# A change to a kernel

A Trainium2 kernel in raw Bass. Each change is traced through the code before it is run; then its result is given, and at the end why.

## The inputs

The reference program's inputs, by name, type and shape:

~~~text
x: float32 [8, 128, 512]
ctx_4096: float32 [8, 128, 512]
pos_BxS2: int32 [8, 128]
mask_BxSxS2_ik0: int32 [8, 128, 128]
g_xattn: float32 [1]
g_ffn: float32 [1]
L0_xattn_Wq: float32 [512, 4096]
L0_xattn_Wk: float32 [512, 1024]
L0_xattn_Wv: float32 [512, 1024]
L0_xattn_Wo: float32 [4096, 512]
L0_ffn_w12: float32 [1024, 512]
L0_ffn_b12: float32 [1024]
L0_ffn_w3: float32 [512, 512]
L0_ffn_b3: float32 [512]
~~~

## The kernel

This version passes the check below. Parts that the changes do not touch are left out, as marked.

~~~python
import concourse.bass as bass
import numpy as np
from concourse import mybir
from contextlib import ExitStack
F32 = mybir.dt.float32
F32R = mybir.dt.float32r
I32 = mybir.dt.int32
ALU = mybir.AluOpType
ACT = mybir.ActivationFunctionType
B, S, E = 8, 128, 512
H, KVH, D = 32, 8, 128
GH = H // KVH
# ... lines 13 to 23 left out
UNITS = 2 * KVH
# ... lines 25 to 29 left out
CHUNKS = 16 + 8 * KVH
# ... lines 31 to 61 left out
def build(nc, x, ctx, pos, mask, g_x, g_f, Wq, Wk, Wv, Wo, w12, b12, w3, b3, out):
    table = nc.inline_tensor(rope_table(), "rope_table")
    table = table.ap() if hasattr(table, "ap") else table
    k_dram = nc.dram_tensor("k_scratch", [UNITS * 128, HB * 2 * S], F32, kind="Internal").ap()
    s_dram = nc.dram_tensor("s_scratch", [4 * 128, GH * S], F32, kind="Internal").ap()
    p_dram = nc.dram_tensor("p_scratch", [4 * 128, GH * S], F32, kind="Internal").ap()
    v_dram = nc.dram_tensor("v_scratch", [2 * KVH * 2 * 128, HB * D], F32, kind="Internal").ap()
# ... lines 69 to 80 left out
    with es:
# ... lines 82 to 84 left out
        wq_hi, wq_lo = place("wq_hi", [128, GH, KT * 128], F32R), place("wq_lo", [128, GH, KT * 128], F32R)
        wo_hi, wo_lo = place("wo_hi", [128, GH, E], F32R), place("wo_lo", [128, GH, E], F32R)
        raw = place("raw", [128, RAW, 512], F32)
        rope = place("rope", [128, 2, TOK], F32)
        mfill = place("mfill", [128, B, S], F32)
        q32 = place("q32", [128, 2, GH, HT], F32)
        q_hi, q_lo = place("q_hi", [128, 2, GH, S], F32R), place("q_lo", [128, 2, GH, S], F32R)
        k_parts = place("k_parts", [128, 2, HB, 2 * S], F32R)
# ... lines 93 to 95 left out
        prob = place("prob", [128, 2, GH, S], F32)
        pT_hi, pT_lo = place("pT_hi", [128, 2, GH, S], F32R), place("pT_lo", [128, 2, GH, S], F32R)
        o_hi, o_lo = place("o_hi", [128, 2, GH, S], F32R), place("o_lo", [128, 2, GH, S], F32R)
# ... lines 99 to 104 left out
        p32 = place("p32", [128, 2, GH * S], F32)
# ... lines 106 to 109 left out
        mask_raw = place("mask_raw", [128, B, S], I32, at["prob"])
        vs_hi = place("vs_hi", [128, 4, 512], F32R, at["q32"])
        vs_lo = place("vs_lo", [128, 4, 512], F32R, at["q32"] + 8192)
        wo1_hi = place("wo1_hi", [128, GH, E], F32R, at["cT_hi"])
        wo1_lo = place("wo1_lo", [128, GH, E], F32R, at["cT_hi"] + 8192)
# ... lines 115 to 120 left out
        ks_parts = place("ks_parts", [128, 2, HB, 2 * S], F32R, at["o_hi"])
# ... lines 122 to 125 left out
        p_blk = place("p_blk", [128, 2, GH * S], F32, at["k32"])
        s_blk = place("s_blk", [128, 2, GH * S], F32, at["cT_lo"])
        s32 = place("s32", [128, 2, GH * S], F32, at["cT_lo"] + 4096)
        mfill2 = place("mfill2", [128, B, S], F32, at["cT_lo"] + 8192)
# ... lines 130 to 133 left out
        rrow = [small[:, 16:20], small[:, 20:24]]
# ... lines 135 to 148 left out
        s_parts = s_banks[:, :].rearrange("p (h two k) -> p h two k", h=GH, two=2)
        up_bank = [f_bank[0][:, :], f_bank[1][:, :], s_banks[:, 0:512], s_banks[:, 512:1024]]
        v_bank = [t_bank, pv_bank]
        def sems(*names):
            return (sem(n) for n in names)
# ... lines 154 to 167 left out
        pos_loaded, mask_loaded, gate_loaded, bias_loaded, bias3_loaded = sems("pos_loaded", "mask_loaded", "gate_loaded", "bias_loaded", "bias3_loaded")
        out_stored = sem("out_stored")
        ident_zero, ident_done = sems("ident_zero", "ident_done")
        dve_small, act_small = sems("dve_small", "act_small")
        dve_go = sem("dve_go")
        dve_st, dve_newton, dve_shift = sems("dve_st", "dve_newton", "dve_shift")
        act_xn = sem("act_xn")
        pe_tile, act_tile, dve_tile = sems("pe_tile", "act_tile", "dve_tile")
        act_whi, pool_wlo, dve_wlo = sems("act_whi", "pool_wlo", "dve_wlo")
        pe_kq, dve_rot, pool_rope = sems("pe_kq", "dve_rot", "pool_rope")
        act_khi, pool_klo = sems("act_khi", "pool_klo")
# ... lines 179 to 185 stand in the diff
        pe_out, dve_acc = sems("pe_out", "dve_acc")
        dve_ftile, act_fhi, pool_flo = sems("dve_ftile", "act_fhi", "pool_flo")
        pe_up, act_silu, dve_gate, act_ghi, dve_glo = sems("pe_up", "act_silu", "dve_gate", "act_ghi", "dve_glo")
        dve_b3, pe_down, dve_out = sems("dve_b3", "pe_down", "dve_out")
# ... lines 190 to 194 left out
        def n_of(gg, c, k):
            return 16 * gg + 2 * c + k
        def unit(c, k, d):
            return (2 * c + k + d) // 2, (2 * c + k + d) % 2
        def u(n):
            return n // 16, n // 2 % 8, n % 2
        def on_pe(n):
            return n < HEAD_T or n >= 4 * UNITS - TAIL_T
        def turned(n):
            return ST0 <= n < ST1
# ... lines 205 to 214 left out
        def by_q_block(ap):
            return ap.rearrange("p (i h r) -> p i h r", i=4, h=GH)
# ... lines 217 to 266 left out
        def wq_src(group, h):
            return Wq[:, bass.ds(group * (GH * D) + h * D, D)].rearrange("(t p) c -> p t c", p=128)
        def wo_src(group, h):
            return Wo[bass.ds(group * (GH * D) + h * D, D), :]
        def pair_chunks(gg, c):
            p = 8 * gg + c if isinstance(gg, int) else None
            r, odd, G1 = c % 4, (c // 4 + 1) % 2, 2 * gg + c // 4 + 1
            last = p is not None and G1 >= KVH
            def wq_chunk(G, h):
                return 16 + 8 * G + h + 1, h, 16 * (2 + G + 1), wq_parts(h), (pe_kq, KBLOCKS + 8 * G - 4 + h + 1)
            def wo_chunk(G, h):
                return 16 + 8 * G + 4 + h + 1, 4 + h, 16 * (2 + G + 1), wo_parts(odd, h), (dve_acc, 8 * (G - 1) + 2)
            if last:
                return []
            if r == 0:
                return ([wq_chunk(G1, 0)] if p == 0 else []) + [wq_chunk(G1, 1), wq_chunk(G1, 2)]
            if r == 1:
                return [wq_chunk(G1, 3), wo_chunk(G1, 0)]
            if r == 2:
                return [wo_chunk(G1, 1), wo_chunk(G1, 2)]
            return [wo_chunk(G1, 3)] + ([] if p is not None and G1 + 1 >= KVH else [wq_chunk(G1 + 1, 0)])
# ... lines 288 to 322 left out
        def _(sp):
# ... lines 324 to 350 left out
            v_rows = v_dram.rearrange("(h g t p) c -> h g t p c", h=2, g=KVH, t=2)
# ... lines 352 to 362 left out
            def load_v(half, group):
                for t, part in enumerate((v_hi, v_lo)):
                    sp.dma_start(f32(part[:, half].rearrange("p b d -> p (b d)")),
                                 v_dram[bass.ds(group * 256 + (2 * half * KVH + t) * 128, 128), :]).then_inc(v_loaded[half], 16)
            kk = vi = 0
            for i, blk in enumerate(STAGE):
# ... lines 369 to 374 left out
                elif blk[0] == "V":
# ... lines 376 to 390 left out
            def load_chunk(o, G):
                sp.wait_ge(pool_wlo, pool_split(16 + 8 * (G - 1) + o))
                dst = raw[:, o, :]
                if o < 4:
                    dst = dst.rearrange("p (t c) -> p t c", t=KT)
                sp.dma_start(dst, wq_src(G, o) if o < 4 else wo_src(G, o - 4)).then_inc(raw_loaded[o], 16)
            def next_unit(half, G):
                sp.wait_ge(pe_score, 8 * (G - 1) + 4 * half + 4)
                load_k(half, G)
                sp.wait_ge(pe_pv, 8 * (G - 1) + 4 * half + 4)
                load_v(half, G)
            def store_p(gg, c, k):
                n = n_of(gg, c, k)
# ... lines 404 to 406 left out
            def load_p(gg, c, k):
                n = n_of(gg, c, k)
# ... lines 409 to 415 left out
            def next_k(half, G):
                sp.wait_ge(pe_score, 8 * (G - 1) + 4 * half + 4)
                load_k(half, G)
            def next_v(half, G):
                sp.wait_ge(pe_pv, 8 * (G - 1) + 4 * half + 4)
                load_v(half, G)
            def store_s(n):
                k, slot = n % 2, n % 4
                sp.wait_ge(dve_sblk, n + 1 - ST0)
                sp.dma_start(s_dram[slot * 128:(slot + 1) * 128, :], s_blk[:, k, :]).then_inc(s_stored[k], 16)
            def load_s(n):
                k, slot, m = n % 2, n % 4, (n - ST0) // 2
                sp.wait_ge(s_stored[k], 16 * (m + 1))
                if m:
# ... lines 430 to 458 stand in the diff
                load_chunk(o, 1)
            load_chunk(0, 2)
# ... lines 461 to 471 left out
            def ffn_load(t):
# ... lines 473 to 476 left out
                elif t == RAW:
# ... lines 478 to 488 left out
            next_v(0, KVH - 1)
            ffn_load(4)
            next_k(1, KVH - 1)
            ffn_load(5)
            next_v(1, KVH - 1)
# ... lines 494 to 512 left out
        def _(pe):
# ... lines 514 to 524 left out
            def tile(what, b):
# ... lines 526 to 531 left out
                elif what == "x":
# ... lines 533 to 555 left out
            def v_block(vi):
                b, j = vi % 8, vi // 8
                tk = slice(b * S, (b + 1) * S)
# ... lines 559 to 567 left out
            def q_block(gg, e, r=None):
                bank = (e if r is None else r) % 2
                r = KBLOCKS + 16 * gg + e if r is None else r
                if isinstance(gg, int) and 16 * gg + e < 8:
                    s = WQ_CHUNK[e % 4]
                else:
                    s = 16 * gg + 16 + 8 * (e // 8) + e % 4
                pe.wait_ge(act_whi, s + 1)
                pe.wait_ge(pool_wlo, pool_split(s))
                pe.wait_ge(dve_rot, r - 1)
                hi, lo = wq_parts(e % 4)
                half = (e // 4) % 2
                tk = slice(half * HT, (half + 1) * HT)
                for k in range(KT):
                    w = slice(k * 128, (k + 1) * 128)
                    mm = three(f_bank[bank][:, :], (hi[:, w], lo[:, w]), (xT_hi[:, k, tk], xT_lo[:, k, tk]), k == 0, k == KT - 1)
                mm.then_inc(pe_kq, 1)
# ... lines 585 to 599 left out
            for i, blk in enumerate(STAGE[:-1]):
# ... lines 601 to 605 left out
                elif blk[0] == "V":
                    v_block(vi)
                    vi += 1
                else:
                    if blk[1] == 0:
                        tiles_done(tile_of("x", 7))
                    q_block(0, blk[1], r)
# ... lines 613 to 615 left out
            def scores(gg, c, k):
                n = n_of(gg, c, k)
# ... lines 618 to 622 left out
                if turned(n):
# ... lines 624 to 627 left out
                    three(s_banks[:, 512 * k:512 * k + 512], (k_parts[:, half, b, 0:S], k_parts[:, half, b, S:2 * S]),
# ... lines 629 to 632 left out
                elif n >= 1:
                    pe.wait_ge(dve_mask, n)
                for h in range(GH):
                    nc.tensor.matmul(s_banks[:, 256 * h:256 * (h + 1)], q_hi[:, k, h, :], k_parts[:, half, b, :], start=True, stop=False)
                    mm = nc.tensor.matmul(s_banks[:, 256 * h:256 * h + 128], q_lo[:, k, h, :], k_parts[:, half, b, 0:128], start=False, stop=True)
# ... lines 638 to 644 stand in the diff
                    pe.wait_ge(act_pThi, n)
                    pe.wait_ge(dve_pTlo, turn_of(n) - 1)
                transpose4(t_bank, lambda h: prob[:, k, h, :]).then_inc(pe_pT, 1)
            def pv(gg, c, k):
                n = n_of(gg, c, k)
# ... lines 650 to 662 left out
            def out_proj(gg, c, k):
                n = n_of(gg, c, k)
                s = 16 * gg + 16 + 8 * (c // 4) + GH + 3
                pe.wait_ge(act_ohi, n + 1)
                pe.wait_ge(dve_olo, n + 1)
                pe.wait_ge(act_whi, s + 1)
                pe.wait_ge(pool_wlo, pool_split(s))
                bank = bank_of_out(gg, c, k)
                if bank is not o_bank[k]:
                    pe.wait_ge(dve_rot, ROTS - 1 + k)
                elif isinstance(gg, int) and 8 * gg + c == PAIRS - 1:
                    pe.wait_ge(dve_acc, n - 1)
                else:
                    pe.wait_ge(dve_acc, n + 1)
                for h in range(GH):
                    mm = three(bank[:, :], (o_hi[:, k, h, :], o_lo[:, k, h, :]), wo_parts((c // 4) % 2, h), h == 0, h == GH - 1)
# ... lines 679 to 687 stand in the diff
            scores(0, 0, 1)
            prob_transpose(0, 0, 0)
            q_block(0, 6)
            pv(0, 0, 0)
            q_block(0, 7)
            scores(0, 1, 0)
            prob_transpose(0, 0, 1)
            q_block(0, 8)
            scores(0, 1, 1)
            pv(0, 0, 1)
# ... lines 698 to 704 stand in the diff
                pe.wait_ge(act_xn, B + b + 1)
                if b < 2:
                    pe.wait_ge(dve_mask, 8 * KVH)
                elif b < 4:
                    tiles_done(H_T + b - 2)
                elif b == 4:
                    pe.wait_ge(act_pThi, 8 * KVH)
                    pe.wait_ge(dve_pTlo, HEAD_T + TAIL_T)
                elif b == 5:
                    pe.wait_ge(act_ohi, 8 * KVH)
                    pe.wait_ge(dve_olo, 8 * KVH)
                else:
                    pe.wait_ge(dve_acc, 8 * KVH + b - 5)
                transpose4(h_bank(b), lambda k: xnorm2[:, b % 4, k * 128:(k + 1) * 128]).then_inc(pe_tile, 1)
            def up(half, m):
# ... lines 720 to 724 left out
                elif i == 0:
                    pe.wait_ge(dve_acc, 8 * KVH)
# ... lines 727 to 735 left out
            def down(half, b):
# ... lines 737 to 746 left out
                for m in range(4):
                    ts = slice(b * 128, (b + 1) * 128)
# ... lines 749 to 778 stand in the diff
            out_proj(3, 3, 0)
            pv(3, 4, 0)
            out_proj(3, 3, 1)
# ... lines 782 to 784 left out
            out_proj(3, 4, 0)
# ... lines 786 to 788 left out
            out_proj(3, 4, 1)
# ... lines 790 to 792 left out
            out_proj(3, 5, 0)
# ... lines 794 to 796 left out
            out_proj(3, 5, 1)
            prob_transpose(3, 7, 0)
            pv(3, 6, 1)
            out_proj(3, 6, 0)
            prob_transpose(3, 7, 1)
            pv(3, 7, 0)
            out_proj(3, 6, 1)
# ... lines 804 to 806 left out
            out_proj(3, 7, 0)
            h_tile(2)
            h_tile(3)
            out_proj(3, 7, 1)
# ... lines 811 to 831 left out
        def _(act):
            act.dma_start(pos_raw[:, :], pos.rearrange("b s -> s b"), allow_slow_non_contiguous=True).then_inc(pos_loaded, 16)
            def hi(dst, src, s):
                nc.scalar.activation(dst, src, ACT.Copy).then_inc(s, 1)
# ... lines 836 to 843 left out
            def first_chunk(s):
# ... lines 845 to 847 left out
                elif s in WQ_CHUNK:
                    act.wait_ge(pe_v, 8)
                elif s >= 20:
                    act.wait_ge(pe_v, 16)
                hi(first_dst(s)[0], raw[:, s % RAW, :], act_whi)
            def split_chunk(done, slot, loaded, dst, free):
                act.wait_ge(raw_loaded[slot], loaded)
                act.wait_ge(*free)
                hi(dst[0], raw[:, slot, :], act_whi)
            def k_hi_copy(kk):
# ... lines 858 to 860 left out
                hi(ks_parts[:, kk % 2, :, 0:S], k4(k32[:, kk % 2]), act_khi)
# ... lines 862 to 869 left out
            def normalise(dst, b):
                nc.scalar.activation(dst, resid[:, b, :], ACT.Identity, bias=shift[:, b:b + 1], scale=rstd[:, b:b + 1]).then_inc(act_xn, 1)
# ... lines 872 to 877 left out
            def q_hi_copy(gg, c, k):
                n = n_of(gg, c, k)
                b = 2 * (c % 2) + k
                if isinstance(n, int) and n < 2:
                    act.wait_ge(pool_rope, ROT_ORDER.index(("Q", 3)) + 1)
                else:
                    act.wait_ge(pool_rope, KBLOCKS + 16 * gg + 4 * (c // 2) + 4)
                if isinstance(n, int) and n < 2:
                    act.wait_ge(pe_kq, ROT_ORDER.index(("K", 6 + n, 1)) + 1)
                else:
                    act.wait_ge(pe_score, n - 1)
                hi(q_hi[:, k], q32[:, (c // 2) % 2, :, b * S:(b + 1) * S], act_qhi)
            def exps(gg, c, k):
                n = n_of(gg, c, k)
                act.wait_ge(dve_mask, n + 1)
                for h in range(GH):
# ... lines 894 to 899 stand in the diff
                    act.wait_ge(pe_pT, turn_of(n))
                else:
# ... lines 902 to 908 left out
            def o_hi_copy(gg, c, k):
                n = n_of(gg, c, k)
                act.wait_ge(pe_pv, n + 1)
                if isinstance(n, int) and n < 2:
                    act.wait_ge(k_stored[0], 16 * KBLOCKS // 2)
                    act.wait_ge(k_stored[1], 16 * KBLOCKS // 2)
                else:
                    act.wait_ge(pe_out, n - 1)
                hi(o_hi[:, k], k4(pv_bank[:, :]), act_ohi)
# ... lines 918 to 925 left out
            for i, blk in enumerate(STAGE):
# ... lines 927 to 931 left out
                if i == 34:
                    q_hi_copy(0, 0, 0)
                if i == 35:
                    q_hi_copy(0, 0, 1)
# ... lines 936 to 947 left out
                    nc.scalar.activation(small[:, 24:26], graw, ACT.Tanh).then_inc(act_small, 1)
            def ffn_hi(t):
# ... lines 950 to 959 stand in the diff
                act.wait_ge(pe_kq, ROT_ORDER.index(("K", KVH - 1, 1)) + 1)
# ... lines 961 to 979 stand in the diff
            q_hi_copy(0, 2, 1)
            pT_hi_copy(0, 1, 0)
            for n in range(4, 52):
                step(n)
            def h_norm(b):
# ... lines 985 to 987 left out
                nc.scalar.activation(xnorm2[:, b % 4, :].rearrange("p (k i a) -> p i k a", k=4, i=4), resid[:, b, :].rearrange("p (i k a) -> p i k a", i=4, k=4),
                                     ACT.Identity, bias=shift[:, b:b + 1], scale=rstd[:, b:b + 1]).then_inc(act_xn, 1)
# ... lines 990 to 1001 left out
            def gated_hi(i):
                a_hi = wo_hi if i < 4 else act1_hi
                act.wait_ge(dve_gate, i + 1)
                if i == 0:
                    act.wait_ge(pe_out, 8 * (KVH - 1))
# ... lines 1007 to 1013 stand in the diff
            q_hi_copy(3, 3, 1)
            o_hi_copy(3, 1, 0)
            pT_hi_copy(3, 2, 0)
# ... lines 1017 to 1026 stand in the diff
            o_hi_copy(3, 2, 1)
# ... lines 1028 to 1066 stand in the diff
            pT_hi_copy(3, 7, 1)
            h_norm(0)
            h_norm(1)
# ... lines 1070 to 1072 left out
            o_hi_copy(3, 7, 1)
# ... lines 1074 to 1106 left out
        def _(pool):
# ... lines 1108 to 1121 left out
            def split_chunk(done, slot, loaded, dst, free):
                pool.wait_ge(act_whi, done)
                minus(dst[1], raw[:, slot, :], f32(dst[0]), pool_wlo)
            def add_k(r, kk):
# ... lines 1126 to 1131 left out
                if turned(8 * group + 4 * half):
                    dst, c, s = apart(dst), together(c), together(s)
                nc.gpsimd.tensor_tensor(dst, c, s, ALU.add).then_inc(pool_rope, 1)
            def k_lo_split(kk):
                pool.wait_ge(act_khi, kk + 1)
                minus(ks_parts[:, kk % 2, :, S:2 * S], k4(k32[:, kk % 2]), f32(ks_parts[:, kk % 2, :, 0:S]), pool_klo)
            def add_q(gg, e, r=None):
                ts = (e if r is None else r) % 2
                pool.wait_ge(dve_rot, (KBLOCKS + 16 * gg + e if r is None else r) + 1)
                if isinstance(gg, int) and 16 * gg + e < 8:
                    pool.wait_ge(pe_tile, tile_of("ctx", 7) + 1)
                    pool.wait_ge(v_stored[e % 4], v_stores(e % 4, 16))
                else:
                    pool.wait_ge(act_qhi, 16 * gg + 4 * (e // 4) - 4)
                    pool.wait_ge(pool_qlo, 16 * gg + 4 * (e // 4) - 4)
                dst, c, s = q32[:, (e // 4) % 2, e % 4, :], t_cos[:, ts, :], t_sin[:, ts, :]
                if turned(16 * gg + 4 * (e // 4)):
                    dst, c, s = apart(dst), together(c), together(s)
                nc.gpsimd.tensor_tensor(dst, c, s, ALU.add).then_inc(pool_rope, 1)
            def q_lo_split(gg, c, k):
# ... lines 1152 to 1160 stand in the diff
                nc.gpsimd.tensor_tensor(heads_by_q_block(pT_lo[:, k]), by_q_block(p32[:, k]), heads_by_q_block(f32(pT_hi[:, k])),
                                        ALU.subtract).then_inc(pool_pTlo, 1)
            for b in range(6):
# ... lines 1164 to 1168 left out
            kk = r = 0
            for i, blk in enumerate(STAGE):
                if i == 34:
# ... lines 1172 to 1178 stand in the diff
                if blk[0] == "K":
                    add_k(r, kk)
                    r += 1
                elif blk[0] == "Q":
                    add_q(0, blk[1], r)
                    r += 1
                for s in SPLITS_AT.get(i, []):
# ... lines 1186 to 1259 stand in the diff
            ffn_lo(10)
            ffn_lo(11)
        @block.vector
        def _(dve):
            dve.sem_inc(dve_acc, 2)
            dve.wait_ge(pos_loaded, 16)
            nc.vector.tensor_scalar(posf, pos_raw[:, :], 0.0, float(MAX_POS), ALU.is_lt, ALU.mult).then_inc(dve_small, 1)
# ... lines 1267 to 1280 left out
            def inv_std_begin(b0, b1, done):
                v, y = var[:, b0:b1], rstd[:, b0:b1]
                newton_op(nc.vector.tensor_scalar(v, mv[:, b0:b1, 1], EPS, None, ALU.add), done + 1)
                newton_op(nc.vector.tensor_scalar(y.bitcast(I32), v.bitcast(I32), -0.5, float(0x5F3759DF), ALU.mult, ALU.add), done + 2)
            def newton_step(b0, b1, done, step):
                v, y, t = var[:, b0:b1], rstd[:, b0:b1], newton[:, b0:b1]
                done += 2 + 3 * step
                newton_op(nc.vector.scalar_tensor_tensor(out=t, in0=y, scalar=-0.5, in1=y, op0=ALU.mult, op1=ALU.mult), done + 1)
                newton_op(nc.vector.tensor_tensor(t, t, v, ALU.mult), done + 2)
                newton_op(nc.vector.scalar_tensor_tensor(out=y, in0=t, scalar=1.5, in1=y, op0=ALU.add, op1=ALU.mult), done + 3)
# ... lines 1291 to 1294 left out
            def shifts(b0, b1):
                nc.vector.scalar_tensor_tensor(out=shift[:, b0:b1], in0=mv[:, b0:b1, 0], scalar=-1.0, in1=rstd[:, b0:b1],
                                               op0=ALU.mult, op1=ALU.mult).then_inc(dve_shift, 1)
# ... lines 1298 to 1306 left out
            def times(dst, a, b_, scaled):
                if scaled:
                    return nc.vector.scalar_tensor_tensor(out=dst, in0=a, scalar=SCORE_SCALE, in1=b_, op0=ALU.mult, op1=ALU.mult)
                return nc.vector.tensor_tensor(dst, a, b_, ALU.mult)
            def rot_cos(r, ts, half, scaled, fixed):
# ... lines 1312 to 1316 left out
                elif fixed and r == 2:
# ... lines 1318 to 1323 left out
            def cos_q(gg, e):
                rot_cos(KBLOCKS + 16 * gg + e, e % 2, (e // 4) % 2, False, False)
            def sin_q(e):
                rot_sin(e % 2, (e // 4) % 2, False)
# ... lines 1328 to 1342 left out
            for i, blk in enumerate(STAGE[:-1]):
# ... lines 1344 to 1366 left out
                if i == 14:
                    dve.wait_ge(mask_loaded, 16)
                    nc.vector.tensor_scalar(mfill[:, :, :], mask_raw[:, :, :], 0.0, MASKED, ALU.is_equal, ALU.mult).then_inc(dve_small, 1)
            def prob_free(n):
                if HEAD_T <= n < HEAD_T + 2:
                    dve.wait_ge(pe_pT, n - 1)
                elif n - 2 >= 4 * UNITS - TAIL_T:
                    dve.wait_ge(pe_pT, turn_of(n - 2))
                elif n >= HEAD_T:
                    dve.wait_ge(dve_pblk, n - 1 - HEAD_T)
            def score_blocks(gg, c, k):
                n = n_of(gg, c, k)
# ... lines 1379 to 1381 left out
                nc.vector.transpose(s_blk[:, k, :].rearrange("p (i h a) -> p i h a", i=4, h=GH),
                                    s_banks[:, 512 * k:512 * k + 512].rearrange("p (h i b) -> p i h b", h=GH, i=4)).then_inc(dve_sblk, 1)
            def mask_turned(gg, c, k):
                n = n_of(gg, c, k)
                dve.wait_ge(s_loaded[k], 16 * ((n - ST0) // 2 + 1))
                prob_free(n)
                if n == ST0:
                    dve.wait_ge(act_mask2, 1)
                scores = s32[:, k, :].rearrange("p (j h a) -> p h j a", j=4, h=GH)
                fill = mfill2[:, n % B, :].rearrange("p (j a) -> p j a", j=4)
                for h in range(GH):
                    op = nc.vector.tensor_tensor_reduce(prob[:, k, h, :].rearrange("p (j a) -> p j a", j=4), scores[:, h], fill, 1.0, HUGE,
                                                        ALU.add, ALU.min, nmin[k][:, h:h + 1])
                op.then_inc(dve_mask, 1)
            def mask_first(gg, c, k):
                n = n_of(gg, c, k)
# ... lines 1398 to 1402 left out
                nc.vector.tensor_tensor(prob[:, k], s_parts[:, :, 1, :], mfill[:, b, :].unsqueeze(1).to_broadcast([128, GH, S]),
                                        ALU.add).then_inc(dve_masked, 1)
            def mask_rest(gg, c, k):
                n = n_of(gg, c, k)
                dve.wait_ge(dve_masked, masked_turn(n))
                dve.sem_inc(dve_go, 1)
                for h in range(GH):
                    op = nc.vector.tensor_tensor_reduce(prob[:, k, h, :], s_parts[:, h, 0, :], prob[:, k, h, :], 1.0, HUGE,
                                                        ALU.add, ALU.min, nmin[k][:, h:h + 1])
                op.then_inc(dve_mask, 1)
            def mask_scores(gg, c, k):
                mask_first(gg, c, k)
                mask_rest(gg, c, k)
            def recip(gg, c, k):
                dve.wait_ge(act_exp, n_of(gg, c, k) + 1)
# ... lines 1418 to 1424 stand in the diff
                    dve.wait_ge(p_stored[k], 16 * swap_turn(gg, c) - 16)
                keys = prob[:, k].rearrange("p h (j a) -> p j h a" if turned(n) else "p h (a j) -> p j h a", j=4)
                nc.vector.transpose(p_blk[:, k, :].rearrange("p (j h b) -> p j h b", j=4, h=GH),
                                    keys).then_inc(dve_pblk, 1)
            def pT_lo_split(gg, c, k):
                dve.wait_ge(act_pThi, n_of(gg, c, k) + 1)
                lo(pT_lo[:, k], k4(t_bank[:, :]), pT_hi[:, k], dve_pTlo)
            def o_lo_split(gg, c, k):
                dve.wait_ge(act_ohi, n_of(gg, c, k) + 1)
                lo(o_lo[:, k], k4(pv_bank[:, :]), o_hi[:, k], dve_olo)
            def add_out(gg, c, k):
                b = (2 * c + k) % B
                dve.wait_ge(pe_out, n_of(gg, c, k) + 1)
# ... lines 1438 to 1452 stand in the diff
            def h_lo(b):
                dve.wait_ge(act_tile, H_T + b + 1)
                sl = slice(b * 128, (b + 1) * 128)
                lo(xT_lo[:, :, sl], k4(h_bank(b)[:, :]), xT_hi[:, :, sl], dve_tile)
            dve.wait_ge(act_small, 1)
            mask_scores(0, 0, 0)
# ... lines 1459 to 1461 left out
            cos_q(0, 5)
            mask_scores(0, 0, 1)
            pT_lo_split(0, 0, 0)
            sin_q(5)
            recip(0, 0, 1)
            cos_q(0, 6)
            sin_q(6)
            o_lo_split(0, 0, 0)
            cos_q(0, 7)
            mask_scores(0, 1, 0)
            pT_lo_split(0, 0, 1)
            sin_q(7)
# ... lines 1474 to 1480 stand in the diff
            p_blocks(0, 1, 1)
            add_out(0, 0, 0)
            score_blocks(0, 2, 0)
            cos_q(0, 9)
            sin_q(9)
# ... lines 1486 to 1493 left out
            def gate(i):
# ... lines 1495 to 1498 left out
                nc.vector.scalar_tensor_tensor(out=t_sin[:, i % 2, :], in0=up_bank[2 * (i % 2) + 1], scalar=b12_col[:, 4 + i % 4:5 + i % 4],
                                               in1=t_cos[:, i % 2, :], op0=ALU.add, op1=ALU.mult).then_inc(dve_gate, 1)
# ... lines 1501 to 1504 left out
            def bias3(n):
                if n == 0:
                    dve.wait_ge(bias3_loaded, 16)
                dve.wait_ge(dve_acc, 8 * KVH + 2)
                nc.vector.scalar_tensor_tensor(out=resid[:, n, :], in0=b3_row[:, :], scalar=tg_f, in1=resid[:, n, :],
                                               op0=ALU.mult, op1=ALU.add).then_inc(dve_b3, 1)
            def result(n):
                dve.wait_ge(pe_down, n + 1)
# ... lines 1513 to 1563 stand in the diff
            mask_scores(3, 5, 1)
            add_out(3, 3, 0)
            recip(3, 5, 0)
            ffn_tile(6)
            o_lo_split(3, 4, 0)
            add_out(3, 3, 1)
            recip(3, 5, 1)
            mask_scores(3, 6, 0)
            o_lo_split(3, 4, 1)
# ... lines 1573 to 1576 left out
            mask_scores(3, 6, 1)
            o_lo_split(3, 5, 0)
# ... lines 1579 to 1581 left out
            mask_scores(3, 7, 0)
            h_stats(1)
            o_lo_split(3, 5, 1)
# ... lines 1585 to 1587 left out
            mask_scores(3, 7, 1)
            o_lo_split(3, 6, 0)
# ... lines 1590 to 1596 left out
            o_lo_split(3, 6, 1)
# ... lines 1598 to 1601 left out
            o_lo_split(3, 7, 0)
# ... lines 1603 to 1607 left out
            o_lo_split(3, 7, 1)
# ... lines 1609 to 1682 left out
~~~

## The check

Each version is built for the chip and then run in the instruction-level simulator with its race detector on. The run must end, and the outputs must be finite and agree with the reference within bounds. A version can fail by a data race, a semaphore race, a deadlock, NaN or inf, wrong values, a read of memory that it has not written, or a refusal by the build. The simulator fills memory that was never written with NaN and refuses most reads of bytes that still belong to an earlier tile.

## Change 1, to the kernel above

~~~diff
--- before.py
+++ after.py
@@ -179,7 +179,7 @@
         pe_v, act_vhi, dve_vlo = sems("pe_v", "act_vhi", "dve_vlo")
         act_qhi, pool_qlo = sems("act_qhi", "pool_qlo")
         pe_score, dve_masked, dve_mask = sems("pe_score", "dve_masked", "dve_mask")
-        act_exp, dve_recip, pool_norm = sems("act_exp", "dve_recip", "pool_norm")
+        act_exp, dve_recip, act_norm = sems("act_exp", "dve_recip", "act_norm")
         pe_pT, dve_pblk, act_pThi = sems("pe_pT", "dve_pblk", "act_pThi")
         dve_pTlo, pool_pTlo = sems("dve_pTlo", "pool_pTlo")
         pe_pv, act_ohi, dve_olo = sems("pe_pv", "act_ohi", "dve_olo")
@@ -430,29 +430,32 @@
                     sp.wait_ge(dve_mask, n - 1)
                 sp.dma_start(s32[:, k, :].rearrange("p (j x) -> p j x", j=4),
                              s_dram[slot * 128:(slot + 1) * 128, :].rearrange("(j b) (i x) -> (b i) j x", j=4, i=4)).then_inc(s_loaded[k], 16)
+            def load_next_chunk(n):
+                G, r, k = n // 8, n // 2 % 4, n % 2
+                if k == 0 and G + 2 < KVH:
+                    load_chunk(2 * r + 1, G + 2)
+                elif k == 1 and r < 3 and G + 2 < KVH:
+                    load_chunk(2 * r + 2, G + 2)
+                elif k == 1 and r == 3 and G + 3 < KVH:
+                    load_chunk(0, G + 3)
             def step(n):
                 G, r, k = n // 8, n // 2 % 4, n % 2
+                if turned(n + 1):
+                    store_s(n + 1)
                 if n >= 1 and not on_pe(n - 1):
                     load_p(*u(n - 1))
-                if k == 0 and G + 2 < KVH:
-                    load_chunk(2 * r + 1, G + 2)
-                if turned(n + 1):
-                    store_s(n + 1)
-                if k == 1:
-                    if r < 3 and G + 2 < KVH:
-                        load_chunk(2 * r + 2, G + 2)
-                    elif r == 3 and G + 3 < KVH:
-                        load_chunk(0, G + 3)
-                    if r == 0 and G > 0:
-                        next_v(1, G)
-                    if r == 1:
-                        next_k(0, G + 1)
-                    if r == 3:
-                        next_k(1, G + 1)
-                elif r == 3:
-                    next_v(0, G + 1)
                 if turned(n + 1):
                     load_s(n + 1)
+                if n >= 1:
+                    load_next_chunk(n - 1)
+                if k == 1 and r == 0 and G > 0:
+                    next_v(1, G)
+                if k == 1 and r == 1:
+                    next_k(0, G + 1)
+                if k == 0 and r == 3:
+                    next_v(0, G + 1)
+                if k == 1 and r == 3:
+                    next_k(1, G + 1)
                 if not on_pe(n):
                     store_p(*u(n))
             for o in range(4, 8):
@@ -638,7 +641,7 @@
                 mm.then_inc(pe_score, 1)
             def prob_transpose(gg, c, k):
                 n = n_of(gg, c, k)
-                pe.wait_ge(pool_norm, n + 1)
+                pe.wait_ge(act_norm, n + 1)
                 if n == 0:
                     pe.wait_ge(dve_vlo, 16)
                 elif n > 4 * UNITS - TAIL_T or n < HEAD_T:
@@ -679,9 +682,9 @@
                 mm.then_inc(pe_out, 1)
             def step(n):
                 scores(*u(n + 1))
+                q_block(0, n + 6)
+                out_proj(*u(n - 3))
                 pv(*u(n - 2))
-                q_block(0, n + 6)
-                out_proj(*u(n - 2))
             scores(0, 0, 0)
             q_block(0, 4, len(ROT_ORDER) - 1)
             q_block(0, 5)
@@ -698,7 +701,6 @@
             out_proj(0, 0, 0)
             q_block(0, 9)
             scores(0, 2, 0)
-            out_proj(0, 0, 1)
             for n in range(4, 52):
                 step(n)
             def h_tile(b):
@@ -749,30 +751,31 @@
                     mm = three(o_bank[n % 2][:, :], (a_hi[:, m, ts], a_lo[:, m, ts]), (wq_hi[:, m, :], wq_lo[:, m, :]), m == 0, m == 3)
                 mm.then_inc(pe_down, 1)
             pv(3, 1, 0)
-            q_block(3, 10)
+            out_proj(3, 0, 1)
+            q_block(0, 58)
             scores(3, 2, 1)
-            q_block(3, 11)
+            q_block(0, 59)
             pv(3, 1, 1)
             out_proj(3, 1, 0)
             pv(3, 2, 0)
             out_proj(3, 1, 1)
             prob_transpose(3, 2, 1)
             scores(3, 3, 0)
-            q_block(3, 12)
+            q_block(0, 60)
             scores(3, 3, 1)
             pv(3, 2, 1)
-            q_block(3, 13)
+            q_block(0, 61)
             prob_transpose(3, 3, 0)
             scores(3, 4, 0)
             out_proj(3, 2, 0)
             scores(3, 4, 1)
             prob_transpose(3, 3, 1)
-            q_block(3, 14)
+            q_block(0, 62)
             out_proj(3, 2, 1)
             pv(3, 3, 0)
             prob_transpose(3, 4, 0)
             scores(3, 5, 0)
-            q_block(3, 15)
+            q_block(0, 63)
             pv(3, 3, 1)
             scores(3, 5, 1)
             prob_transpose(3, 4, 1)
@@ -894,6 +897,11 @@
                     e = nc.scalar.activation(prob[:, k, h, :], prob[:, k, h, :], ACT.Exp, bias=nmin[k][:, h:h + 1],
                                              scale=-1.0, accum_out=psum_row[k][:, h:h + 1])
                 e.then_inc(act_exp, 1)
+            def norm(gg, c, k):
+                act.wait_ge(dve_recip, n_of(gg, c, k) + 1)
+                for h in range(GH):
+                    p = nc.scalar.activation(prob[:, k, h, :], prob[:, k, h, :], ACT.Copy, scale=rrow[k][:, h:h + 1])
+                p.then_inc(act_norm, 1)
             def pT_hi_copy(gg, c, k):
                 n = n_of(gg, c, k)
                 if on_pe(n):
@@ -950,10 +958,11 @@
                 act.wait_ge(dve_ftile, t + 1)
                 hi(ffn_parts(t)[0], ffn_f32(t), act_fhi)
             def step(n):
-                o_hi_copy(*u(n - 2))
+                o_hi_copy(*u(n - 3))
+                q_hi_copy(*u(n + 2))
                 exps(*u(n))
+                norm(*u(n))
                 split_chunk(*pair_chunks(*u(n)[:2])[n % 2])
-                q_hi_copy(*u(n + 2))
                 pT_hi_copy(*u(n - 1))
             def mask_columns():
                 act.wait_ge(pe_v, 16)
@@ -961,19 +970,22 @@
                 act.wait_ge(dve_small, 4)
                 nc.scalar.activation(mfill2[:, :, :].rearrange("p b (j a) -> p b a j", j=4), mfill[:, :, :].rearrange("p b (a j) -> p b a j", j=4),
                                      ACT.Copy).then_inc(act_mask2, 1)
+            norm(0, 0, 0)
             q_hi_copy(0, 1, 0)
             pT_hi_copy(0, 0, 0)
             split_chunk(*pair_chunks(0, 0)[0])
             split_chunk(*pair_chunks(0, 0)[1])
             exps(0, 0, 1)
+            norm(0, 0, 1)
             q_hi_copy(0, 1, 1)
             o_hi_copy(0, 0, 0)
             split_chunk(*pair_chunks(0, 0)[2])
             pT_hi_copy(0, 0, 1)
             exps(0, 1, 0)
+            norm(0, 1, 0)
             split_chunk(*pair_chunks(0, 1)[0])
-            o_hi_copy(0, 0, 1)
             exps(0, 1, 1)
+            norm(0, 1, 1)
             mask_columns()
             split_chunk(*pair_chunks(0, 1)[1])
             q_hi_copy(0, 2, 0)
@@ -1007,7 +1019,9 @@
                 elif i == 4:
                     act.wait_ge(dve_ftile, FFN_TILES)
                 hi(a_hi[:, i % 4, :], t_sin[:, i % 2, :], act_ghi)
+            o_hi_copy(3, 0, 1)
             exps(3, 2, 0)
+            norm(3, 2, 0)
             split_chunk(*pair_chunks(3, 2)[0])
             q_hi_copy(3, 3, 0)
             pT_hi_copy(3, 1, 1)
@@ -1017,10 +1031,12 @@
             o_hi_copy(3, 1, 1)
             split_chunk(*pair_chunks(3, 2)[1])
             exps(3, 2, 1)
+            norm(3, 2, 1)
             o_hi_copy(3, 2, 0)
             pT_hi_copy(3, 2, 1)
             ffn_hi(0)
             exps(3, 3, 0)
+            norm(3, 3, 0)
             q_hi_copy(3, 4, 0)
             q_hi_copy(3, 4, 1)
             split_chunk(*pair_chunks(3, 3)[0])
@@ -1028,39 +1044,48 @@
             pT_hi_copy(3, 3, 0)
             ffn_hi(1)
             exps(3, 3, 1)
+            norm(3, 3, 1)
             q_hi_copy(3, 5, 0)
             exps(3, 4, 0)
+            norm(3, 4, 0)
             pT_hi_copy(3, 3, 1)
             ffn_hi(2)
             q_hi_copy(3, 5, 1)
             o_hi_copy(3, 3, 0)
             pT_hi_copy(3, 4, 0)
             exps(3, 4, 1)
+            norm(3, 4, 1)
             ffn_hi(3)
             o_hi_copy(3, 3, 1)
             ffn_hi(4)
             pT_hi_copy(3, 4, 1)
             exps(3, 5, 0)
+            norm(3, 5, 0)
             q_hi_copy(3, 6, 0)
             ffn_hi(5)
             q_hi_copy(3, 6, 1)
             o_hi_copy(3, 4, 0)
             exps(3, 5, 1)
+            norm(3, 5, 1)
             pT_hi_copy(3, 5, 0)
             o_hi_copy(3, 4, 1)
             q_hi_copy(3, 7, 0)
             exps(3, 6, 0)
+            norm(3, 6, 0)
             pT_hi_copy(3, 5, 1)
             o_hi_copy(3, 5, 0)
             exps(3, 6, 1)
+            norm(3, 6, 1)
             q_hi_copy(3, 7, 1)
             pT_hi_copy(3, 6, 0)
             o_hi_copy(3, 5, 1)
             exps(3, 7, 0)
+            norm(3, 7, 0)
             ffn_hi(6)
             o_hi_copy(3, 6, 0)
             pT_hi_copy(3, 6, 1)
             exps(3, 7, 1)
+            norm(3, 7, 1)
             pT_hi_copy(3, 7, 0)
             o_hi_copy(3, 6, 1)
             o_hi_copy(3, 7, 0)
@@ -1152,9 +1177,6 @@
                 b = 2 * (c % 2) + k
                 pool.wait_ge(act_qhi, n_of(gg, c, k) + 1)
                 minus(q_lo[:, k], q32[:, (c // 2) % 2, :, b * S:(b + 1) * S], f32(q_hi[:, k]), pool_qlo)
-            def norm(gg, c, k):
-                pool.wait_ge(dve_recip, n_of(gg, c, k) + 1)
-                nc.gpsimd.tensor_tensor(prob[:, k], prob[:, k], rrow[k].unsqueeze(2).to_broadcast([128, GH, S]), ALU.mult).then_inc(pool_norm, 1)
             def pT_lo_split(gg, c, k):
                 pool.wait_ge(act_pThi, n_of(gg, c, k) + 1)
                 pool.wait_ge(pe_pv, n_of(gg, c, k) - 1)
@@ -1172,7 +1194,6 @@
                     q_lo_split(0, 0, 0)
                 if i == 36:
                     q_lo_split(0, 0, 1)
-                    norm(0, 0, 0)
                 if i and STAGE[i - 1][0] == "K":
                     k_lo_split(kk)
                     kk += 1
@@ -1186,74 +1207,58 @@
                     if s not in V_CHUNKS:
                         first_chunk(s)
             def step(n):
-                split_chunk(*pair_chunks(*u(n)[:2])[n % 2])
+                add_q(0, n + 5)
+                split_chunk(*pair_chunks(*u(n - 1)[:2])[(n - 1) % 2])
                 q_lo_split(*u(n + 2))
-                norm(*u(n))
                 pT_lo_split(*u(n - 1))
-                add_q(0, n + 6)
             split_chunk(*pair_chunks(0, 0)[0])
             q_lo_split(0, 1, 0)
             add_q(0, 5)
-            norm(0, 0, 1)
             split_chunk(*pair_chunks(0, 0)[1])
             split_chunk(*pair_chunks(0, 0)[2])
             q_lo_split(0, 1, 1)
             add_q(0, 6)
-            norm(0, 1, 0)
             add_q(0, 7)
             split_chunk(*pair_chunks(0, 1)[0])
-            norm(0, 1, 1)
             q_lo_split(0, 2, 0)
-            split_chunk(*pair_chunks(0, 1)[1])
             q_lo_split(0, 2, 1)
             add_q(0, 8)
             pT_lo_split(0, 1, 0)
-            add_q(0, 9)
             for n in range(4, 52):
                 step(n)
             def ffn_lo(t):
                 pool.wait_ge(act_fhi, t + 1)
                 minus(ffn_parts(t)[1], ffn_f32(t), f32(ffn_parts(t)[0]), pool_flo)
+            split_chunk(*pair_chunks(3, 1)[1])
+            add_q(0, 57)
             split_chunk(*pair_chunks(3, 2)[0])
             q_lo_split(3, 3, 0)
-            norm(3, 2, 0)
             pT_lo_split(3, 1, 1)
             pT_lo_split(3, 2, 0)
-            norm(3, 2, 1)
-            add_q(3, 10)
-            add_q(3, 11)
+            add_q(0, 58)
+            add_q(0, 59)
             q_lo_split(3, 3, 1)
             split_chunk(*pair_chunks(3, 2)[1])
-            norm(3, 3, 0)
             q_lo_split(3, 4, 0)
             split_chunk(*pair_chunks(3, 3)[0])
             q_lo_split(3, 4, 1)
-            norm(3, 3, 1)
-            norm(3, 4, 0)
-            add_q(3, 12)
+            add_q(0, 60)
             q_lo_split(3, 5, 0)
-            add_q(3, 13)
+            add_q(0, 61)
             q_lo_split(3, 5, 1)
-            norm(3, 4, 1)
-            add_q(3, 14)
+            add_q(0, 62)
             ffn_lo(0)
-            add_q(3, 15)
+            add_q(0, 63)
             q_lo_split(3, 6, 0)
-            norm(3, 5, 0)
             q_lo_split(3, 6, 1)
-            norm(3, 5, 1)
             q_lo_split(3, 7, 0)
             ffn_lo(1)
             ffn_lo(2)
-            norm(3, 6, 0)
             q_lo_split(3, 7, 1)
-            norm(3, 6, 1)
-            norm(3, 7, 0)
             ffn_lo(3)
             ffn_lo(4)
             ffn_lo(5)
             ffn_lo(6)
-            norm(3, 7, 1)
             ffn_lo(7)
             ffn_lo(8)
             ffn_lo(9)
@@ -1418,7 +1423,7 @@
                 nc.vector.reciprocal(rrow[k], psum_row[k]).then_inc(dve_recip, 1)
             def p_blocks(gg, c, k):
                 n = n_of(gg, c, k)
-                dve.wait_ge(pool_norm, n + 1)
+                dve.wait_ge(act_norm, n + 1)
                 if isinstance(n, int) and n < HEAD_T + 2:
                     dve.wait_ge(pool_klo, UNITS)
                 else:
@@ -1438,15 +1443,15 @@
                 nc.vector.scalar_tensor_tensor(out=resid[:, b, :], in0=bank_of_out(gg, c, k)[:, :], scalar=tg_x, in1=resid[:, b, :],
                                                op0=ALU.mult, op1=ALU.add).then_inc(dve_acc, 1)
             def step(n):
-                mask_turned(*u(n))
                 if turned(n + 1):
                     score_blocks(*u(n + 1))
-                o_lo_split(*u(n - 2))
+                mask_turned(*u(n))
+                o_lo_split(*u(n - 3))
+                cos_q(0, n + 6)
                 recip(*u(n))
+                sin_q(n + 6)
+                p_blocks(*u(n))
                 add_out(*u(n - 3))
-                p_blocks(*u(n))
-                cos_q(0, n + 6)
-                sin_q(n + 6)
             def h_stats(b):
                 dve.wait_ge(dve_acc, 2 + 8 * (KVH - 1) + b + 1)
                 stats_of(b, 2 * B + 2 * b)
@@ -1474,7 +1479,6 @@
             recip(0, 1, 0)
             mask_scores(0, 1, 1)
             p_blocks(0, 1, 0)
-            o_lo_split(0, 0, 1)
             recip(0, 1, 1)
             cos_q(0, 8)
             sin_q(8)
@@ -1513,51 +1517,52 @@
                 dve.wait_ge(dve_b3, n + 1)
                 nc.vector.scalar_tensor_tensor(out=resid[:, n, :], in0=o_bank[n % 2][:, :], scalar=tg_f, in1=resid[:, n, :],
                                                op0=ALU.mult, op1=ALU.add).then_inc(dve_out, 1)
+            o_lo_split(3, 0, 1)
+            mask_scores(3, 2, 0)
             add_out(3, 0, 1)
-            mask_scores(3, 2, 0)
             o_lo_split(3, 1, 0)
             recip(3, 2, 0)
-            cos_q(3, 10)
+            cos_q(0, 58)
             p_blocks(3, 2, 0)
             ffn_tile(0)
             mask_scores(3, 2, 1)
             ffn_tile(1)
             o_lo_split(3, 1, 1)
-            cos_q(3, 11)
+            cos_q(0, 59)
             add_out(3, 1, 0)
             recip(3, 2, 1)
-            sin_q(10)
+            sin_q(58)
             ffn_tile(2)
-            sin_q(11)
+            sin_q(59)
             o_lo_split(3, 2, 0)
             mask_scores(3, 3, 0)
             ffn_tile(3)
             pT_lo_split(3, 2, 1)
-            cos_q(3, 12)
+            cos_q(0, 60)
             recip(3, 3, 0)
             mask_scores(3, 3, 1)
             add_out(3, 1, 1)
-            sin_q(12)
+            sin_q(60)
             mask_scores(3, 4, 0)
             recip(3, 3, 1)
             pT_lo_split(3, 3, 0)
-            cos_q(3, 13)
-            sin_q(13)
+            cos_q(0, 61)
+            sin_q(61)
             recip(3, 4, 0)
             pT_lo_split(3, 3, 1)
             o_lo_split(3, 2, 1)
             add_out(3, 2, 0)
             mask_scores(3, 4, 1)
-            cos_q(3, 14)
-            sin_q(14)
+            cos_q(0, 62)
+            sin_q(62)
             add_out(3, 2, 1)
             o_lo_split(3, 3, 0)
             mask_scores(3, 5, 0)
             recip(3, 4, 1)
             ffn_tile(4)
             pT_lo_split(3, 4, 0)
-            cos_q(3, 15)
-            sin_q(15)
+            cos_q(0, 63)
+            sin_q(63)
             pT_lo_split(3, 4, 1)
             o_lo_split(3, 3, 1)
             ffn_tile(5)
~~~

### Trace

1. The hunks in diff order.
 - Names: `pool_norm` becomes `act_norm`.
 - SP `step`: `store_s(n+1)` goes first, and chunk reloads are for unit n-1 (`raw`, `pool_wlo`).
 - PE `prob_transpose`: waits on `act_norm`.
 - PE `step`: the order is scores, q_block, `out_proj(n-3)`, `pv(n-2)`. The head loses `out_proj(0,0,1)`, and the tail gains `out_proj(3,0,1)` and writes q_block(3,10..15) as (0,58..63).
 - ACT: a new `norm` (four Copy activations on `prob` with scale `rrow`), `o_hi_copy(n-3)`, `q_hi_copy` before `exps`, and `norm` after each `exps`.
 - Pool: `norm` removed, `add_q(n+5)` first, and the chunk split is for n-1.
 - DVE `p_blocks`: waits on `act_norm`.
 - DVE `step`: score_blocks, mask, `o_lo(n-3)`, cos, recip, sin, p_blocks, `add_out(n-3)`. The head loses `o_lo_split(0,0,1)`, and the tail starts with `o_lo_split(3,0,1)`.

2. Renaming of tail indices. For `q_block(3,10)`, s = 48+16+8+2 = 74. For `q_block(0,58)`, s = 16+8*7+2 = 74. The bank is 0 in both, the half is (10//4)%2 = 0 and (58//4)%2 = 0, and r is KBLOCKS+58 in both. In `add_q` the `act_qhi` wait is 48+8-4 = 52 against 56-4 = 52. Equivalent.

3. Legality and hazards of `norm` on ACT. Operands are SBUF fp32 with a [128,1] scale. The Trainium skill's ScalarE page states that ACTIVATE takes scale as a per-partition pointer operand. The read of `prob` after `exps` on the same engine is ordered by `act.wait_ge(dve_recip, n + 1)`, since `recip` waits `act_exp` n+1. `rrow[k]` is rewritten by recip(n+2), which waits `act_exp` n+3. That increment follows norm(n) on ACT, whose queue the PSUM page calls strict FIFO. Moreover, p_blocks(n) has already waited `act_norm` n+1 on the DVE. Closed.

4. Unit coverage at the seams.
 - out_proj: head 0, steps 4..51 give 1..48, tail 49 (`out_proj(3, 0, 1)`), then 50.
 - `o_hi_copy`, `o_lo_split` and `add_out`: the same, with 49 first in the tail.
 - Pool splits: step 4 does unit 3, step 51 does unit 50, the tail does (3,1)[1], which is unit 51.
 - add_q: head to 8, steps give 9..56, tail 57. No gap or repeat.

5. Does the head deadlock? ACT runs norm(0), q_hi(2), pT_hi(0), two chunk splits, exps(1), norm(1). The DVE reaches `recip(0, 0, 1)` after `pT_lo_split(0, 0, 0)`, which needs pT_hi(0), earlier on ACT. recip(2) sits after `o_lo_split(0, 0, 0)` and `pT_lo_split(0, 0, 1)`, and both ACT copies precede norm(2). recip(3) follows p_blocks(2), which needs norm(2), before norm(3). Closed for the printed lines; lines 1459 to 1461 are left out.

6. Does the steady step deadlock at n = 20? ACT does o_hi(17), q_hi(22), exps(20), norm(20).
 - DVE step 20, before recip(20): score_blocks(21) needs scores(21) at the top of PE step 20. mask_turned(20) needs load_s(20) from SP step 19. o_lo(17) needs o_hi(17), which is ahead of norm(20) on ACT. cos_q(26) needs q_block(26) in PE step 20, second after scores(21).
 - At n = 22, q_hi(24) needs `pool_rope` through block 27. That is `add_q(27)` at the top of Pool step 22, whose `dve_rot` comes from sin_q(27) in DVE step 21.

 Every dependency is on an earlier step or an earlier instruction of the same step.

7. SP at n = 20. load_next_chunk(19) waits the Pool split of unit 19, in Pool step 20 after add_q(25), which needs DVE step 19. Pool's previous step ends with pT_lo(18), needing pT_hi(18) in ACT step 19 and load_p(18) in SP step 19. No cycle. next_v(1,G) at n = 17 needs `pe_pv` 16, and PE step 17 runs pv(15). That needs pT_hi(15) from ACT step 16, so it closes.

8. The end of the loop. n = 51: PE runs scores(52), q_block(57), out_proj(48), pv(49). DVE runs mask(51), o_lo(48), cos_q(57), recip(51), sin_q(57), p_blocks(51), add_out(48). ACT runs o_hi(48), q_hi(53), exps(51), norm(51), split, pT_hi(50). These finish on the same grounds as step 6. After them `act_ohi` = 49 and `dve_recip` = 52.

9. The tail. Does `norm(3, 2, 0)` on ACT wait for a recip that is itself blocked on ACT? Unit (3,2,0) is n = 48+4 = 52, and (3,1,0) is n = 50.
 - ACT order: `o_hi_copy(3, 0, 1)` (act_ohi becomes 50), `exps(3, 2, 0)`, `norm(3, 2, 0)`, `split_chunk(*pair_chunks(3, 2)[0])`, `q_hi_copy(3, 3, 0)`, `pT_hi_copy(3, 1, 1)`, `q_hi_copy(3, 3, 1)`, `o_hi_copy(3, 1, 0)`.
 - DVE order: `o_lo_split(3, 0, 1)`, `mask_scores(3, 2, 0)`, `add_out(3, 0, 1)`, `o_lo_split(3, 1, 0)`, `recip(3, 2, 0)`.

 norm(52) does `act.wait_ge(dve_recip, n_of(gg, c, k) + 1)`, which is dve_recip >= 53. The 53rd increment is `recip(3, 2, 0)`. Ahead of it on the DVE, `o_lo_split(3, 1, 0)` does `dve.wait_ge(act_ohi, n_of(gg, c, k) + 1)`, which is act_ohi >= 51. Only 50 have been posted, and the 51st is `o_hi_copy(3, 1, 0)`, behind norm(52) on ACT.

10. Can anything break that ring? `act_ohi` rises by one per `hi(o_hi[:, k], ..., act_ohi)`. The copies in order are unit 0, steps 4..51 for 1..48, then 49, making 50. `dve_recip` rises only in `recip`, with units 0..51 done, making 52. Both queues run in program order, so neither instruction can be passed. The printed ACT lines from `o_hi_copy(3, 0, 1)` to `o_hi_copy(3, 1, 0)` are contiguous, and so are the DVE lines. Before the change norm(52) was on Pool, so ACT passed exps(52) and reached `o_hi_copy(3, 1, 0)` with no need of recip(52). The move puts that wait in front of the copy.

11. The remaining places, briefly. Later tail pairs, such as `recip(3, 2, 1)` behind `o_lo_split(3, 1, 1)`, have their ACT copy ahead of the norm. They do not matter once ACT stops. The changed tile order in `s_blk` and `s32` uses disjoint ranges (cT_lo and cT_lo+4096, 4096 bytes each), and load_s waits `dve_mask`. No earlier race appears in the printed lines.

12. Weighing. The steady loop closes, and the seam counts match. The ring in step 9 holds on every schedule: ACT waits for dve_recip 53, the DVE waits for act_ohi 51, and each producer sits behind the other's wait. The expected outcome is a hang just after the loop, before any result is stored.

Verdict before the run: it deadlocks (chance of passing: 3 in 100).

### Result

The version deadlocked.

~~~text
DeadlockException: Deadlock detected!
simulate(): machine quiescent with 13 timeline(s) still parked — deadlock:
  Core 0: ACT waits for DVE, DVE waits for ACT.
  Core 0: ACT is stuck at I-6603 (Activation, kernel.py:903): dve_recip (Sem191) is 52 and must be >= 53. DVE I-9231 (Reciprocal, kernel.py:1423) would add 1, but comes 1 instruction after I-9229, where DVE is stuck; 11 more instructions would add to it.
  Core 0: DVE is stuck at I-9229 (TensorTensor, kernel.py:1277): act_ohi (Sem199) is 50 and must be >= 51. ACT I-6621 (Activation, kernel.py:838) would add 1, but comes 13 instructions after I-6603, where ACT is stuck; 13 more instructions would add to it.
  Core 0: PL is stuck at I-7692 (Te
~~~

## Trying a fix

Step 9 found this ring: the message's dve_recip 52 against 53 is `norm(3, 2, 0)` on ACT, and act_ohi 50 against 51 is `o_lo_split(3, 1, 0)` on DVE. The repair must put `o_hi_copy(3, 1, 0)` ahead of that norm. The message's end is cut.

~~~diff
--- before.py
+++ after.py
@@ -1022,5 +1022,4 @@
             o_hi_copy(3, 0, 1)
             exps(3, 2, 0)
-            norm(3, 2, 0)
             split_chunk(*pair_chunks(3, 2)[0])
             q_hi_copy(3, 3, 0)
@@ -1028,4 +1027,5 @@
             q_hi_copy(3, 3, 1)
             o_hi_copy(3, 1, 0)
+            norm(3, 2, 0)
             pT_hi_copy(3, 2, 0)
             o_hi_copy(3, 1, 1)
~~~

With `o_hi_copy(3, 1, 0)` first, act_ohi reaches 51, DVE reaches `recip(3, 2, 0)`, and the norm then runs before `pT_hi_copy(3, 2, 0)`, which needs it through `p_blocks(3, 2, 0)`. The ACT instructions it now follows ran before that recip in the old kernel too. The later printed norms have their `o_hi_copy` and `pT_hi_copy` ahead. The risk is a second ring through left-out DVE lines 1573 to 1587, or a race that the hang hid. Chance of passing: 83 in 100.

The patched version passed the check.

The run confirms the cure: the kernel ends with right values, so neither a second ring nor a race was behind the hang; it was not run on a chip. The patch keeps all of the change and adds no order at `norm(3, 2, 0)`, since on the printed DVE order its reciprocal had to follow that copy anyway. "Must" is too strong: on the printed lines, `recip(3, 2, 0)` before `o_lo_split(3, 1, 0)` breaks the ring too.

## Why change 1 failed

The deciding rule is queue order: the Trainium skill's PSUM page calls the ScalarE and VectorE queues strict FIFO, so a wait at the head of a queue holds everything behind it. Before the change `norm` waited on Pool, and ACT could reach the copy without the reciprocal. A chip would hang too, since the skill's debugging page lists unsatisfiable semaphore waits as a cause.

The trace in hindsight. The forecast was right, and steps 9 and 10 decided it.

One supporting remark is too broad. Step 3 says "p_blocks(n) has already waited `act_norm` n+1", but unit 53 has no `p_blocks`: the printed tail turns it with `prob_transpose(3, 2, 1)`. The closure stands on the ACT order of `norm` before the later `exps`.

Steps 5 and 11 rested partly on left-out lines. The stop at unit 52 confirms that the head and the loop run through, as steps 5 to 8 held. The patched version ran the later ACT norms of step 11 as well and passed, so their order closes and no race was hidden there.

To carry over. When an instruction with its wait moves to another engine's queue, list what now stands behind it there, and check at every hand-ordered call site, not only in the loop, that neither the awaited producer nor anything ahead of it in its own queue needs any of those, directly or through another engine. Here `recip(3, 2, 0)` itself waits only for `act_exp`; it is `o_lo_split(3, 1, 0)` ahead of it that needs the copy.
